# A change to a kernel

A Trainium2 kernel in raw Bass. Each change is traced through the code before it is run; then its result is given, and at the end why.

## The inputs

From the reference program:

~~~python
kernel_name = 'mk_gnn_resnorm_d2_gnn_r8_830ef0'
~~~

The reference program's inputs, by name, type and shape:

~~~text
x: float32 [6250, 64]
src: int32 [200000]
dst: int32 [200000]
edge_type_5: int32 [200000]
edge_weight: float32 [200000]
edge_weight_n2: float32 [200000]
L0_gnn_W0: float32 [5, 64, 64]
L0_gnn_Al0: float32 [5, 64, 64]
L0_gnn_Ar0: float32 [5, 64, 64]
L0_gnn_W1: float32 [5, 64, 64]
L0_gnn_Al1: float32 [5, 64, 64]
L0_gnn_Ar1: float32 [5, 64, 64]
L0_gnn_Wres: float32 [64, 64]
L0_gnn_bres: float32 [64]
L1_gnn_W: float32 [64, 64]
L1_gnn_b: float32 [64]
L1_gnn_deg_coeff: float32 [2]
L1_gnn_coeff_param: float32 [3]
L1_gnn_scale_param: float32 [1]
~~~

## The kernel

This version passes the check below. Parts that the changes do not touch are left out, as marked.

~~~python
from contextlib import ExitStack, contextmanager
import concourse.bass as bass
from concourse import mybir
F32 = mybir.dt.float32
I32 = mybir.dt.int32
ALU = mybir.AluOpType
ACT = mybir.ActivationFunctionType
AX = mybir.AxisListType
DVE, POOL, SP = mybir.EngineType.DVE, mybir.EngineType.Pool, mybir.EngineType.SP
AE = mybir.EngineType.Activation
P = 128
F = 64
T = 5
# ... lines 14 to 19 left out
NT = -(-NODES // P)
# ... lines 21 to 24 left out
JT = 14
ROWLEN = JT * P
ET = ROWS * JT
# ... lines 28 to 32 left out
STRIP = P
# ... lines 34 to 37 left out
RB = 4
HT = JT // 2
SPG = 4
G0 = 42
R1 = (GROUPS - G0) * SPG
# ... lines 43 to 46 left out
BT = 8
# ... lines 48 to 52 left out
A_IDX, A_W, A_BASE, A_REL, A_LO, A_KEY = range(6)
A_DST, A_SRC = A_REL, A_LO
NA = 6
TINY = 1e-30
def take(eng, sem, n=1):
    eng.wait_ge(sem, n).then_inc(sem, -n)
def build(nc, A, out):
    ctx = ExitStack()
    with ctx:
        scopes = []
        def sem(name, keep=False):
            if keep or not scopes:
# ... lines 65 to 69 left out
        def scope():
# ... lines 71 to 73 left out
            sems = sorted(scopes.pop(), key=lambda s: s.num)
# ... lines 75 to 90 left out
        edge = sb("edge", [P, NA, ET + RB * JT])
# ... lines 92 to 110 left out
        tab_l = [nc.dram_tensor(f"messages{l}", [NPAD * T, F], F32) for l in range(2)]
# ... lines 112 to 126 left out
        with scope() as s1, nc.Block() as block:
# ... lines 128 to 133 left out
            off_f = sb("off_f", [P, 2, JT], F32, s1)
# ... lines 135 to 156 left out
            def _(sp):
# ... lines 158 to 160 left out
                for dst, src in ((raw_s, A["src"]), (raw_d, A["dst"]), (raw_t, A["edge_type_5"]),
                                 (row[:, A_W, :], A["edge_weight"]), (row[:, A_BASE, :], A["edge_weight_n2"])):
# ... lines 163 to 177 left out
            def _(pool):
# ... lines 179 to 181 left out
                pool.memset(edge[:, :, ET:ET + RB * JT], 0.0).then_inc(s_idm, 1)
# ... lines 183 to 192 left out
                pool.iota(iota_p[:, :], [[0, 1]], base=NPAD, channel_multiplier=1,
                          allow_small_or_imprecise_dtypes=True).then_inc(s_id, 1)
                pool.iota(iota_f[:, :], [[1, NT * TWIN]], base=0, channel_multiplier=0,
                          allow_small_or_imprecise_dtypes=True).then_inc(s_id, 1)
            @block.scalar
            def _(act):
# ... lines 199 to 210 left out
                for l in range(2):
                    act.wait_ge(s_wt, l + 1)
                    act.activation(wt[l][:, :, :], ps_w[l][0:F, 0:T * F].rearrange("k (t n) -> k t n", t=T), ACT.Copy).then_inc(s_wtc, 1)
                act.wait_ge(s_csm, 1)
                act.activation(csm[:, 0:3], csm[:, 0:3], ACT.Exp, accum_out=csm[:, 3:4]).then_inc(a, 1)
                act.activation(csm[:, 5:6], csm[:, 4:5], ACT.Exp, scale=-1.0).then_inc(a, 1)
                act.wait_ge(a, 2)
                act.activation(csm[:, 6:7], csm[:, 5:6], ACT.Ln, bias=1.0).then_inc(a, 1)
                def copy(i, q):
                    act.activation(xs[q][:, :].rearrange("p (c f) -> p c f", f=F), x_sb[:, bass.ds(i * CH, CH), :], ACT.Copy).then_inc(s_xs, 1)
                def keep(i, q):
                    take(act, s_xturned)
                    for k, m in ((0, 4), (1, CH - 4)):
                        last = act.activation(feat[:, bass.ds(i * (CH * P) + k * 4 * P, m * P)], ps_turn[q][0:F, k * 512:k * 512 + m * P], ACT.Copy)
                    last.then_inc(s_xkept, 1)
                act.wait_ge(s_x, 32)
                chunks(act, copy, keep)
                act.wait_ge(s_xkept, NCH)
                act.wait_ge(s_z, 1)
                act.activation(lg[0:ROWS, :], lg[0:ROWS, :], ACT.Exp, scale=-1.0).then_inc(a, 1)
# ... lines 231 to 233 left out
                for q in range(2):
                    act.sem_inc(s_turn_free[q], 1)
                with act.Fori(0, JT // 2) as i:
                    for q in range(2):
                        take(act, s_turn_free[q])
                        act.activation(turn[0:ROWS, q, :, :], row[0:ROWS, :, bass.ds(i * (2 * P) + q * P, P)], ACT.Copy).then_inc(s_turn_in[q], 1)
            @block.vector
            def _(dve):
# ... lines 242 to 251 left out
                dve.memset(row[tail_row:ROWS, A_W, :], 0.0).then_inc(s_pad, 1)
# ... lines 253 to 285 left out
                dve.tensor_copy(off_i[R, :].rearrange("p (b k) -> p b k", b=2)[:, :, 0:HT], off_f[R, 0, :].rearrange("p (b k) -> p b k", b=2)).then_inc(s_off, 1)
# ... lines 287 to 289 left out
                link(dve.tensor_tensor(key.rearrange("p (j q) -> p j q", q=P), raw_d[R, :].rearrange("p (j q) -> p j q", q=P),
                                       off_f[R, 1, :].rearrange("p (j o) -> p j o", o=1).to_broadcast([ROWS, JT, P]), ALU.subtract))
# ... lines 292 to 307 left out
                link(dve.tensor_tensor(base, base, row[R, A_W, :], ALU.mult))
# ... lines 309 to 317 left out
                for q in range(2):
                    dve.sem_inc(s_turned_free[q], 1)
                with dve.Fori(0, JT // 2) as i:
                    for q in range(2):
                        take(dve, s_turned[q])
                        dve.sem_inc(s_turn_free[q], 1)
                        for h in range(2):
                            last = dve.tensor_copy(edge.ap().rearrange("p a (r j) -> p a r j", j=JT)[:, 3 * h:3 * h + 3, 0:ROWS, bass.ds(2 * i + q, 1)].rearrange("p a r j -> p a (r j)"),
# ... lines 326 to 328 left out
            def _(pe):
# ... lines 330 to 352 left out
                with pe.Fori(0, JT // 2) as i:
# ... lines 354 to 360 left out
        def table_phase(layer):
# ... lines 362 to 364 left out
            with scope() as s2, nc.Block() as block:
# ... lines 366 to 383 left out
                def _(dve):
                    def inputs(i, q):
                        x = feat[:, bass.ds(i * (CH * P), CH * P)]
# ... lines 387 to 419 left out
                def _(sp):
                    rows = tab_l[layer].ap().rearrange("(i p t) f -> p i (t f)", p=P, t=T)
                    def store(i, q):
                        take(sp, s_msg)
                        sp.sem_inc(s_prod_free, 1)
                        sp.dma_start(rows[:, bass.ds(i * CH, CH), :], msg[q][:, :, :]).then_inc(s_out[q], 16)
                    for q in range(2):
                        sp.sem_inc(s_out[q], 16)
# ... lines 428 to 440 left out
                def _(act):
# ... lines 442 to 445 left out
                    def products(i, q):
                        take(act, s_prod_free)
                        for c in range(CH):
                            take(act, s_h)
                            if layer:
                                act.activation(skip[:, bass.ds(i * CH + c, 1), :].rearrange("p c f -> p (c f)"), ps_h[c][:, T * F + natt:ncol], ACT.Copy)
                            act.activation(prod[q][:, c, :], ps_h[c][:, 0:T * F + natt], ACT.Copy).then_inc(s_prod if c == CH - 1 else s_h_free, 1)
                        take(act, s_lk)
                        act.sem_inc(s_h_free, 1)
                        if layer == 0:
                            act.activation(lk[q][:, :, :], lk[q][:, :, :], ACT.Sigmoid).then_inc(s_att, 1)
                        else:
                            act.activation(lk[q][:, :, :], lk[q][:, :, :], ACT.Exp, scale=-1.0).then_inc(s_att, 1)
                    act.sem_inc(s_h_free, CH)
                    act.sem_inc(s_prod_free, 2)
                    chunks(act, inputs, products)
        def general_edges(n):
            with scope() as s5, nc.Block() as block:
# ... lines 464 to 468 left out
                s_pad, s_rows, s_f, s_z, s_zd = (sem(f"g_{k}{n}") for k in ("pad", "rows", "f", "z", "zd"))
                s_in, s_out, s_back = (sem(f"g_{k}{n}") for k in ("in", "out", "back"))
                @block.vector
                def _(dve):
# ... lines 473 to 478 left out
                    with dve.Fori(0, JT) as i:
                        take(dve, s_out)
                        for k, arr in enumerate((A_SRC, A_DST)):
                            last = dve.tensor_copy(edge.ap().rearrange("p a (r j) -> p a r j", j=JT)[:, arr, 0:ROWS, bass.ds(i, 1)].rearrange("p r j -> p (r j)"),
# ... lines 483 to 485 left out
                def _(act):
                    act.wait_ge(s_f, 1)
                    act.sem_inc(s_back, 1)
                    with act.Fori(0, JT) as i:
                        take(act, s_back)
                        act.activation(turn[0:ROWS, :, :], rowf[0:ROWS, :, bass.ds(i * P, P)], ACT.Copy).then_inc(s_in, 1)
                @block.tensor
                def _(pe):
                    with pe.Fori(0, JT) as i:
# ... lines 495 to 511 left out
        def edge_phase(n, tabs, width, key, tables):
            ng = len(tabs)
            with scope() as s3, nc.Block() as block:
                idx = sb(f"idx{n}", [P, 2, ng, BT], I32, s3)
                keyf = sb(f"keyf{n}", [P, 2, BT], F32, s3)
                rows = sb(f"rows{n}", [P, 2, ng, BT, width], F32, s3)
# ... lines 518 to 526 left out
                s_idx = [sem(f"s_idx{n}{q}") for q in range(2)]
                s_idx_free = [sem(f"s_idx_free{n}{q}") for q in range(2)]
                s_got = [sem(f"s_got{n}{q}", True) for q in range(2)]
                s_rows_free = [sem(f"s_rows_free{n}{q}") for q in range(2)]
                s_key, s_wm, s_sum = sem(f"s_key{n}"), sem(f"s_wm{n}"), sem(f"s_sum{n}")
# ... lines 532 to 537 left out
                def _(pool):
                    def gather(q, first=False):
                        take(pool, s_idx[q])
                        if not first:
                            take(pool, s_rows_free[q])
                        for g in range(ng):
                            for k in range(BT):
                                pool.indirect_dma_start(rows[:, q, g, k, :], None, tabs[g][0].ap(),
                                                        bass.IndirectOffsetOnAxis(ap=idx[:, q, g, k:k + 1], axis=0)).then_inc(s_got[q], 16)
                    def scatter(q, done=None):
                        take(pool, s_out)
                        for k in range(BT):
                            if done is not None:
                                pool.wait_ge(s_add[k], done).then_inc(s_out_free[1 - q], 1)
                            pool.indirect_dma_start(tables[k].ap(), bass.IndirectOffsetOnAxis(ap=sidx[:, q, k:k + 1], axis=0),
# ... lines 553 to 568 left out
                def _(act):
                    for q in range(2):
                        act.sem_inc(s_idx_free[q], 1)
                    with act.Fori(0, NB // 2) as i:
                        for q in range(2):
                            take(act, s_idx_free[q])
                            for g in range(ng):
                                last = act.activation(idx[:, q, g, :], edge[:, tabs[g][1], bass.ds(i * (2 * BT) + q * BT, BT)], ACT.Copy)
                            last.then_inc(s_idx[q], 1)
                            act.activation(keyf[:, q, :], edge[:, key, bass.ds(i * (2 * BT) + q * BT, BT)], ACT.Copy).then_inc(s_keyf, 1)
                @block.tensor
                def _(pe):
                    pe.sem_inc(s_key_free, 1)
                    with pe.Fori(0, NB // 2) as i:
                        for q in range(2):
# ... lines 584 to 589 left out
                            take(pe, s_wm)
# ... lines 591 to 594 left out
                def _(dve):
# ... lines 596 to 598 left out
                    for q in range(2):
                        dve.sem_inc(s_out_free[q], BT)
                    with dve.Fori(0, NB // 2) as i:
                        for q in range(2):
                            at = i * (2 * BT) + q * BT
                            take(dve, s_key)
                            kq = keyf[:, q, :].rearrange("p (k o) -> p k o", o=1).to_broadcast([P, BT, P])
                            link(dve.tensor_tensor(same[:, :, :], ps_key[:, :].rearrange("p (k c) -> p k c", k=BT), kq, ALU.is_equal))
                            dve.sem_inc(s_key_free, 1)
                            low = lower[:, :].rearrange("p (o c) -> p o c", o=1).to_broadcast([P, BT, P])
                            link(dve.tensor_tensor(before[:, :, :], same[:, :, :], low, ALU.mult))
                            link(dve.tensor_reduce(dup[:, 0, :], before[:, :, :], AX.X, ALU.max))
                            spare = iota_p[:, 0:1].to_broadcast([P, BT])
                            link(dve.tensor_tensor(dup[:, 1, :], spare, keyf[:, q, :], ALU.subtract))
                            link(dve.tensor_tensor(dup[:, 2, :], dup[:, 1, :], dup[:, 0, :], ALU.mult))
                            take(dve, s_out_free[q], BT)
                            link(dve.tensor_tensor(sidx[:, q, :], dup[:, 2, :], keyf[:, q, :], ALU.add))
                            dve.wait_ge(s_got[q], i * (16 * BT * ng) + 16 * BT * ng).then_inc(s_idx_free[q], 1)
                            if n < 2:
                                wq = edge[:, A_W, bass.ds(at, BT)].rearrange("p (k o) -> p k o", o=1).to_broadcast([P, BT, F])
                                dve.tensor_tensor(wmsg[:, :, :], rows[:, q, 0, :, :], wq, ALU.mult).then_inc(s_wm, 1)
                            else:
                                link(dve.tensor_tensor(wmsg[:, :, :], rows[:, q, 0, :, 0:F], rows[:, q, 1, :, 0:F], ALU.mult))
                                link(dve.tensor_reduce(sc[:, 0, :], wmsg[:, :, :], AX.X, ALU.add))
                                link(dve.tensor_tensor(sc[:, 1, :], rows[:, q, 0, :, F], rows[:, q, 1, :, F], ALU.mult))
                                link(dve.tensor_scalar(sc[:, 1, :], sc[:, 1, :], EPS_SIM, None, ALU.max))
                                link(dve.reciprocal(sc[:, 2, :], sc[:, 1, :]))
                                link(dve.tensor_tensor(sc[:, 0, :], sc[:, 0, :], sc[:, 2, :], ALU.mult))
                                link(dve.tensor_scalar(sc[:, 3, :], sc[:, 0, :], 0.0, coeff[:, 0:1], ALU.max, ALU.mult))
                                link(dve.tensor_scalar(sc[:, 4, :], sc[:, 0, :], 0.0, coeff[:, 1:2], ALU.min, ALU.mult))
                                link(dve.tensor_tensor(sc[:, 3, :], sc[:, 3, :], sc[:, 4, :], ALU.add))
                                link(dve.tensor_tensor(sc[:, 5, :], sc[:, 3, :], edge[:, A_BASE, bass.ds(at, BT)], ALU.mult))
                                cq = sc[:, 5, :].rearrange("p (k o) -> p k o", o=1).to_broadcast([P, BT, F])
                                dve.tensor_tensor(wmsg[:, :, :], rows[:, q, 1, :, 0:F], cq, ALU.mult).then_inc(s_wm, 1)
                            take(dve, s_sum)
                            dve.sem_inc(s_rows_free[q], 1)
                            dve.tensor_copy(outm[:, q, :, :], ps_sum[:, :].rearrange("p (k f) -> p k f", k=BT)).then_inc(s_out, 1)
        def general_sums(n):
            with scope() as s6, nc.Block() as block:
                buf = [sb(f"gbuf{n}{k}", [P, NT, F], F32, s6) for k in range(2)]
                s_load, s_used, v = [sem(f"s_load{n}{k}") for k in range(2)], sem(f"s_used{n}"), sem(f"v_sums{n}")
                @block.sync
                def _(sp):
                    for k in range(BT):
                        if k >= 2:
                            sp.wait_ge(s_used, k - 1)
                        sp.dma_start(buf[k % 2][:, :, :], sums[n][k].ap()[0:NPAD, :].rearrange("(i p) f -> p i f", p=P)).then_inc(s_load[k % 2], 16)
                @block.vector
                def _(dve):
                    for k in range(BT):
                        dve.wait_ge(s_load[k % 2], 16 * (k // 2 + 1))
                        if k:
                            dve.wait_ge(s_used, k)
                            dve.tensor_tensor(acc[:, :, :], acc[:, :, :], buf[k % 2][:, :, :], ALU.add).then_inc(s_used, 1)
                        else:
                            dve.tensor_copy(acc[:, :, :], buf[0][:, :, :]).then_inc(s_used, 1)
                for other in (block.scalar, block.tensor, block.gpsimd):
                    other(lambda eng: eng.sem_inc(v, 1))
        def general_path(n):
            general_edges(n)
            tabs = [(tab_l[n], A_IDX)] if n < 2 else [(tab_g, A_SRC), (tab_g, A_DST)]
            edge_phase(n, tabs, F if n < 2 else F + 1, A_DST if n < 2 else A_SRC, sums[n])
            general_sums(n)
        def fast_path(l):
            rows_it, sept_it = ((16, 24), (8, 8))[l]
            sept0, slot0 = ((0, 0), (G0 * SPG, G0 + 1))[l]
            tile0 = sept0 * HT
            tiles_it = sept_it * HT
            begin = [u * tiles_it // rows_it for u in range(rows_it + 1)]
            starts = {begin[u]: u for u in range(rows_it)}
            ends = {begin[u + 1] - 1: u for u in range(rows_it)}
            with scope() as s8, nc.Block() as block:
                KB = 4
                AHEAD = KB - 1
                strip = [sb(f"strip{l}{k}", [P, NT, STRIP], F32, s8) for k in range(2)]
                turned = [sb(f"turned{l}{k}", [P, 4 * P], F32, s8) for k in range(2)]
                idx = sb(f"fidx{l}", [P, RB, JT], I32, s8)
                rows = sb(f"frows{l}", [P, RB, JT, F], F32, s8)
                hot = sb(f"hot{l}", [P, 2, JT, WIN], F32, s8)
                hot_lo = sb(f"hot_lo{l}", [P, 2, HT, P], F32, s8)
                hot_key = sb(f"hot_key{l}", [P, KB, NT * TWIN], F32, s8)
                zcol = sb(f"zcol{l}", [P, 1], F32, s8)
                ps_sum = psum(f"fps_sum{l}", [P, 512], s8)
                ps_iota = psum(f"fps_iota{l}", [P, 512], s8)
                ps_b = [psum(f"fps_b{l}{k}", [P, 512], s8) for k in range(KB)]
# ... lines 684 to 690 stand in the diff
                s_t, s_t_free, s_piece = (fs(n) for n in ("t", "t_free", "piece"))
                v, v_agg, s_zc, s_iota = fs("v"), fs("v_agg"), fs("zc"), fs("iota")
                PIECES = [list(range(k, min(k + 4, NT))) for k in range(0, NT, 4)]
                PER = [PIECES[0:4], PIECES[4:8], PIECES[8:12], PIECES[12:13]]
                def side(k, piece):
                    return (piece[0] // 4 + (1 - k) * len(PIECES)) % 2
                @block.gpsimd
                def _(pool):
                    for q in range(RB):
                        pool.sem_inc(s_rows_free[q], 1)
                    with pool.Fori(0, LOOPS) as i:
                        for u in range(rows_it):
                            q = u % RB
                            take(pool, s_idx[q])
                            take(pool, s_rows_free[q])
                            for k in range(JT):
                                pool.indirect_dma_start(rows[:, q, k, :], None, tab_l[l].ap(),
                                                        bass.IndirectOffsetOnAxis(ap=idx[:, q, k:k + 1], axis=0)).then_inc(s_got[q], 16)
                @block.scalar
# ... lines 710 to 723 stand in the diff
                        indices(u, u)
                    for j in range(2):
                        act.sem_inc(s_stored[j], 16)
                    act.wait_ge(s_zc, 1)
                    zero(strip[0][:, :, :], NT).then_inc(s_zeroed[0], 1)
# ... lines 729 to 742 stand in the diff
                def _(sp):
                    def store(slot, k):
                        for n, piece in enumerate(PIECES):
                            take(sp, s_piece)
                            if n == len(PIECES) - 1:
                                sp.sem_inc(s_zeroed[k], 1)
                            a, b = piece[0], piece[-1] + 1
                            j = side(k, piece)
                            sp.dma_start(adj.ap()[bass.ds(slot, 1), :, a * P:b * P].rearrange("o w n -> (o w) n"), turned[j][:, 0:(b - a) * P]).then_inc(s_stored[j], 16)
                    with sp.Fori(0, LOOPS) as i:
                        for j in range(sept_it // SPG):
                            store(i * (sept_it // SPG) + (j + slot0), 1 - j % 2)
                    store(LOOPS * (sept_it // SPG) + slot0, 1)
                @block.tensor
                def _(pe):
                    def turn(k, piece):
                        if piece[0] == 0:
                            take(pe, s_full[k])
                        take(pe, s_t_free)
                        for n, hi in enumerate(piece):
                            last = pe.transpose(ps_t[side(k, piece)][:, n * P:(n + 1) * P], strip[k][:, hi, :], ident[:, :])
                        last.then_inc(s_t, 1)
                    def sum_row(u):
                        take(pe, s_wm)
                        for k in range(JT):
                            last = pe.matmul(ps_sum[0:F, 0:WIN], rows[:, u % RB, k, :], hot[:, u % 2, k, :], start=(k == 0), stop=(k == JT - 1))
                        last.then_inc(s_agg, 1)
                    pe.sem_inc(s_t_free, 2)
                    with pe.Fori(0, LOOPS) as i:
                        for s in range(sept_it):
                            todo = list(PER[s % SPG])
                            for k in range(HT):
                                n = s * HT + k
                                take(pe, s_key)
                                pe.matmul(ps_b[n % KB][:, 0:NT * TWIN], hot_lo[:, s % 2, k, :], hot_key[:, n % KB, :], start=True, stop=True).then_inc(s_b, 1)
                                if starts.get(n, 0) > 0:
                                    sum_row(starts[n] - 1)
                                if todo and (k % 2 == 1 or k == HT - 1):
                                    turn(1 - s // SPG % 2, todo.pop(0))
                        sum_row(rows_it - 1)
                    for u in range(4):
                        for piece in PER[u]:
                            turn(1, piece)
                @block.vector
                def _(dve):
                    dve.memset(zcol[:, :], 0.0).then_inc(s_zc, 1)
                    dve.tensor_copy(ps_iota[:, 0:P], iota_f[:, 0:P]).then_inc(s_iota, 1)
                    dve.wait_ge(s_iota, 1)
                    dve.memset(feat[:, :], 0.0).then_inc(v_agg, 1)
                    dve.sem_inc(v, 1)
                    windows = {}
                    def per_edge(array, at, n, width):
                        return edge[:, array, bass.ds(at, n)].rearrange("p (k o) -> p k o", o=1).to_broadcast([P, n, width])
                    def one_hot(out_ap, array, at, n, width):
                        return dve.tensor_tensor(out_ap, ps_iota[:, 0:width].rearrange("p (o c) -> p o c", o=1).to_broadcast([P, n, width]),
                                                 per_edge(array, at, n, width), ALU.is_equal)
                    def key(i, n):
                        at = i * tiles_it + (n + tile0)
                        dve.tensor_scalar(hot_key[:, n % KB, :], iota_f[:, :], edge[:, A_KEY, bass.ds(at, 1)], edge[:, A_BASE, bass.ds(at, 1)],
                                          ALU.is_equal, ALU.mult).then_inc(s_key, 1)
                    def add_sums(u):
                        take(dve, s_agg)
                        dve.sem_inc(s_rows_free[u % RB], 1)
                        take(dve, v_agg)
                        part = feat[:, bass.ds(windows[u], WIN)]
                        dve.tensor_tensor(part, part, ps_sum[0:F, 0:WIN], ALU.add).then_inc(v_agg, 1)
                    one_hot(hot_lo[:, 0, :, :], A_LO, tile0, HT, P)
                    for n in range(AHEAD):
                        key(0, n)
                    with dve.Fori(0, LOOPS) as i:
                        for s in range(sept_it):
                            _, offv = nc.values_load_multi_w_load_instructions(offs[0:1, bass.ds(i * (sept_it * 8) + (s + sept0) * 8, HT)], engines=[DVE], min_val=0, max_val=STRIP - TWIN, skip_runtime_bounds_check_because="the windows were checked")
                            one_hot(hot_lo[:, (s + 1) % 2, :, :], A_LO, i * tiles_it + ((s + 1) * HT + tile0), HT, P)
                            st = s // SPG % 2
                            if s % SPG == 0:
                                take(dve, s_zeroed[st])
                            for k in range(HT):
                                n = s * HT + k
                                if n in starts:
                                    u = starts[n]
                                    row = i * rows_it + u
                                    _, (windows[u],) = nc.values_load_multi_w_load_instructions(firsts[0:1, bass.ds(2 * row, 1)], engines=[DVE], min_val=0, max_val=NODES - 1, skip_runtime_bounds_check_because="the windows were checked")
                                take(dve, s_b)
                                take(dve, v)
                                part = strip[st][:, :, bass.ds(offv[k], TWIN)]
                                dve.tensor_tensor(part, part, ps_b[n % KB][:, 0:NT * TWIN].rearrange("p (h w) -> p h w", w=TWIN), ALU.add).then_inc(v, 1)
                                key(i, n + AHEAD)
                                if n - 2 in starts:
                                    u = starts[n - 2]
                                    one_hot(hot[:, u % 2, :, :], A_REL, (i * rows_it + u) * JT, JT, WIN)
                                if starts.get(n - 3, 0) > 0:
                                    add_sums(starts[n - 3] - 1)
                                if s % SPG == SPG - 1 and k == HT - 1:
# ... lines 836 to 845 stand in the diff
        def last_rows():
            CB, NA, LAG = 4, 4, 3
            OWN = 6
            first_row, n_rows = R1, ROWS - R1
            before = [0] + READY[:-1]
            units, visits, first_of = [], [], []
            for c in range(NCH):
                first_of.append(len(units))
                for b in range(2 * c + 2):
                    ps = range(before[c] if b < 2 * c else 0, READY[c])
                    visits.append((b, len(units), len(units) + len(ps) - 1))
                    units += [(b, p) for p in ps]
            first_of.append(len(units))
            visit_of = {u: k for k, (b, lo, hi) in enumerate(visits) for u in range(lo, hi + 1)}
            again = {}
            for k, (b, lo, hi) in enumerate(visits):
                again[k] = [j for j in range(k) if visits[j][0] == b]
            STEPS = ["back", "ln", "std", "ln2", "xt0", "xk0", "xt1", "xk1", "wh", "skip", "store", "nrm", "unit", "ut0", "uk0", "ut1", "uk1", "win", "load"]
            needs = [max(0, 16 * (c + 1) + 1 - first_row) if c < NCH - 1 else n_rows for c in range(NCH)]
            plan, shared = [], {}
            chain = [(c, step) for c in range(NCH) for step in STEPS]
            done, todo_u = 0, 0
            def some(n, rows_added):
                nonlocal done, todo_u
                for _ in range(n):
                    for _ in range(2):
                        if done < len(chain) and rows_added >= needs[chain[done][0]]:
                            plan.append(("fin",) + chain[done])
                            done += 1
                    if todo_u < first_of[done // len(STEPS)]:
                        plan.append(("unit", todo_u))
                        todo_u += 1
            plan.append(("hot", 0))
            for r in range(n_rows):
                if r + 1 < n_rows:
                    plan.append(("hot", r + 1))
                some(OWN - 1, r)
                plan.append(("sum", r))
                some(1, r)
                plan.append(("add", r))
            alone = todo_u
            while done < len(chain) or todo_u < len(units):
                some(1, n_rows)
            on_pool = [u for u in range(alone, len(units)) if (u - alone) % 2 == 1]
            plan += [("unit", u) for u in range(len(units), len(units) + LAG + 2)]
            count = {}
            by = [0, 0]
            for u in range(len(units)):
                k = int(u in on_pool)
                by[k] += 1
                count[u] = (k, by[k])
            with ExitStack() as s4, scope() as s12, nc.Block() as block:
                unit_t = sb("unit_t", [P, NGPAD], F32, s4)
                wh_g = sb("wh_g", [P, GROUPS, F], F32, s4)
                unit_g = sb("unit_g", [P, PAIRS, STRIP], F32, s4)
                pos = sb("pos", [P, 2, 2, SB], F32, s4)
                idx = sb("lidx", [P, RB, JT], I32, s4)
                rows = sb("lrows", [P, RB, JT, F], F32, s4)
                hot = sb("lhot", [P, 2, JT, WIN], F32, s4)
                t1 = sb("t1", [P, CH, F], F32, s4)
                t2 = sb("t2", [P, CH, F], F32, s4)
                both = sb("both", [P, CH * P], F32, s4)
                nrm = sb("nrm", [P, NT], F32, s4)
                low = sb("low", [P, 2], F32, s4)
                adj_x = sb("adj_x", [P, 2, SB], F32, s4)
                con_x = sb("con_x", [P, 2, SB], F32, s4)
                spare_e = edge.ap()[:, A_LO:A_KEY + 1, :].rearrange("p a e -> p (a e)")
                spare_a = acc.ap().rearrange("p i f -> p (i f)")
                adj_b = [spare_e[:, k * 2 * SB:(k + 1) * 2 * SB].rearrange("p (g n) -> p g n", g=2) for k in range(NA - 1)] + [adj_x[:, :, :]]
                con = [spare_a[:, k * 2 * SB:(k + 1) * 2 * SB].rearrange("p (g n) -> p g n", g=2) for k in range(CB - 1)] + [con_x[:, :, :]]
                stage_u = both[:, :].rearrange("p (c a f) -> p c a f", c=CH, a=2)
                xt = both[0:F, :]
                out_t = sums_t
                ps_sum = psum("l_sum", [P, 512], s4)
                ps_h = psum("l_h", [P, 512], s4)
                ps_c = [psum(f"l_c{k}", [P, 2, 512], s4) for k in range(2)]
                ps_o = [psum(f"l_o{k}", [P, 512], s4) for k in range(2)]
                def ls(name):
                    return sem(f"l_{name}")
                s_idx, s_idx_free, s_rows_free = ([ls(f"{n}{q}") for q in range(RB)] for n in ("idx", "idx_free", "rows_free"))
                s_got = [sem(f"l_got{q}", True) for q in range(RB)]
                s_hot, s_agg, s_add = (ls(n) for n in ("hot", "agg", "add"))
# ... lines 928 to 933 left out
                s_zero, s_wz, s_tab, s_min, s_minT, v = (ls(n) for n in ("zero", "wz", "tab", "min", "minT", "v"))
# ... lines 935 to 947 left out
                def _(pool):
                    for q in range(RB):
                        pool.sem_inc(s_rows_free[q], 1)
                    with pool.Fori(0, n_rows // RB):
                        for q in range(RB):
                            take(pool, s_idx[q])
                            take(pool, s_rows_free[q])
                            for k in range(JT):
                                pool.indirect_dma_start(rows[:, q, k, :], None, tab_l[1].ap(),
                                                        bass.IndirectOffsetOnAxis(ap=idx[:, q, k:k + 1], axis=0)).then_inc(s_got[q], 16)
# ... lines 958 to 960 left out
                def _(sp):
# ... lines 962 to 970 left out
                    for event in plan:
# ... lines 972 to 976 left out
                        elif event[0] == "fin":
# ... lines 978 to 985 left out
                            elif step == "load":
                                sp.wait_ge(s_tab, 16 * (c + 1))
                                for g in groups_of(c):
                                    at = nc.values_load(firsts[0:1, 4 * g + 1:4 * g + 2], engines=[SP], min_val=0, max_val=NODES - 1, skip_runtime_bounds_check_because="dst is below the number of nodes")
                                    sp.dma_start(wh_g[:, g:g + 1, :], wh_rows.ap()[bass.ds(at, STRIP), :].rearrange("p (o f) -> p o f", o=1)).then_inc(s_whg[c], 16)
                    sp.wait_ge(s_whg[NCH - 1], 16 * len(groups_of(NCH - 1)))
                @block.tensor
                def _(pe):
# ... lines 994 to 1017 left out
                    def sum_row(r):
# ... lines 1019 to 1021 left out
                        pe.wait_ge(s_got[r % RB], (r // RB + 1) * JT * 16).then_inc(s_idx_free[r % RB], 1)
                        for k in range(JT):
                            last = pe.matmul(ps_sum[0:F, 0:WIN], rows[:, r % RB, k, :], hot[:, r % 2, k, :], start=(k == 0), stop=(k == JT - 1))
# ... lines 1025 to 1074 left out
                def _(act):
                    def indices(r):
                        act.activation(idx[:, r % RB, :], edge[:, A_IDX, (first_row + r) * JT:(first_row + r + 1) * JT], ACT.Copy).then_inc(s_idx[r % RB], 1)
                    def unit_kept(c, half):
                        lo, n = HALF[half]
                        at = (c * CH + lo) * P
                        act.activation(unit_t[:, at:at + n * P], ps_h[:, 0:n * P], ACT.Copy).then_inc(s_uk, 1)
                    for r in range(RB):
                        indices(r)
                    for event in plan:
                        if event[0] == "unit":
                            u = event[1]
                            if u < len(units):
                                act.wait_ge(s_c, u + 1)
                                act.activation(pos[:, u % 2, :, :], ps_c[u % 2][:, :, 0:SB], ACT.Relu, scale=coeff[:, 4:5]).then_inc(s_pos, 1)
                        elif event[0] == "add":
                            r = event[1]
                            if r + RB < n_rows:
                                take(act, s_idx_free[r % RB])
                                indices(r + RB)
                        elif event[0] == "fin":
# ... lines 1096 to 1099 left out
                            elif step in ("xk0", "xk1"):
# ... lines 1101 to 1103 left out
                                act.activation(xt[:, lo * P:(lo + n) * P], ps_h[0:F, 0:n * P], ACT.Copy).then_inc(s_xk, 1)
# ... lines 1105 to 1113 left out
                            elif step == "win":
                                act.wait_ge(s_uk, 2 * c + 2)
                                for g in groups_of(c):
                                    h, p = g % 2, g // 2
                                    at = nc.values_load(firsts[0:1, 4 * g + 1:4 * g + 2], engines=[AE], min_val=0, max_val=NODES - 1, skip_runtime_bounds_check_because="dst is below the number of nodes")
                                    act.activation(unit_g[h * F:(h + 1) * F, p, :], unit_t[h * F:(h + 1) * F, bass.ds(at, STRIP)], ACT.Copy).then_inc(s_win, 1)
                @block.vector
                def _(dve):
# ... lines 1122 to 1138 left out
                    def weights(r):
                        if r >= 2:
                            dve.wait_ge(s_agg, r - 1)
                        for j in range(JT):
                            at = (first_row + r) * JT + j
                            last = dve.tensor_scalar(hot[:, r % 2, j, :], iota_f[:, 0:WIN], edge[:, A_REL, at:at + 1], edge[:, A_W, at:at + 1], ALU.is_equal, ALU.mult)
                        last.then_inc(s_hot, 1)
                    def add_sums(r):
# ... lines 1147 to 1149 left out
                        dve.sem_inc(s_rows_free[r % RB], 1)
                        if r:
                            dve.wait_ge(s_add, r)
                        part = feat[:, bass.ds(window, WIN)]
# ... lines 1154 to 1222 left out
        def turn_back(name, cols, k, eye, own=False):
            with scope() as s9, nc.Block() as block:
# ... lines 1225 to 1228 left out
                def _(pool):
                    pool.sem_inc(s_sp, 1)
# ... lines 1231 to 1237 left out
                def _(act):
                    def keep(i, q):
                        take(act, s_out)
                        act.activation(acc[:, bass.ds(i * CH, CH), :], ps[q][:, 0:CH * F].rearrange("p (c f) -> p c f", f=F), ACT.Copy).then_inc(s_free, 1)
                    chunks(act, nothing, keep)
                @block.vector
                def _(dve):
                    def copy(i, q):
                        take(dve, s_free)
                        dve.tensor_copy(stage[q][0:k, :], cols[0:k, bass.ds(i * (CH * P), CH * P)]).then_inc(s_in, 1)
                    dve.sem_inc(s_free, 2)
# ... lines 1249 to 1262 left out
        def turn_in():
            with scope() as s15, nc.Block() as block:
# ... lines 1265 to 1268 left out
                def _(pool):
                    pool.sem_inc(s_sp, 1)
# ... lines 1271 to 1274 left out
                def _(act):
                    with act.Fori(0, NT) as i:
                        take(act, s_out)
                        act.activation(feat[:, bass.ds(i * P, P)], ps[:, :], ACT.Copy).then_inc(s_free, 1)
                @block.vector
                def _(dve):
                    dve.sem_inc(s_free, 1)
                    with dve.Fori(0, NT) as i:
                        take(dve, s_free)
                        dve.tensor_copy(ti[:, :], acc[:, bass.ds(i, 1), :].rearrange("p o f -> p (o f)")).then_inc(s_in, 1)
# ... lines 1285 to 1306 left out
        def normalise():
            with scope() as s11, nc.Block() as block:
              v, s_var, s_std = sem("v_n1"), sem("s_var1"), sem("s_std1")
              s_stage, s_turned, s_xt, s_wh, s_sq, s_nrm, s_pad = (sem(f"n_{k}") for k in ("stage", "turned", "xt", "wh", "sq", "nrm", "pad"))
# ... lines 1311 to 1314 left out
              ps_t = psum("ps_t2", [P, 2, 512], s11)
# ... lines 1316 to 1322 left out
              def _(sp):
                  sp.sem_inc(s_other, 1)
              @block.scalar
              def _(act):
                  def turned(i, q):
                      take(act, s_turned)
                      for k, m in ((0, 4), (1, CH - 4)):
                          last = act.activation(xt[q][0:F, k * 4 * P:(k * 4 + m) * P], ps_t[0:F, k, 0:m * P], ACT.Copy)
# ... lines 1331 to 1333 left out
                  chunks(act, turned, nothing)
# ... lines 1335 to 1337 left out
              def _(pe):
                  def turn(i, q):
                      take(pe, s_stage)
                      for c in range(CH):
                          last = pe.matmul(ps_t[0:F, c // 4, c % 4 * P:(c % 4 + 1) * P], stage[q][:, c * F:(c + 1) * F], ident[:, :], start=True, stop=True)
# ... lines 1343 to 1351 left out
              def _(dve):
# ... lines 1353 to 1355 left out
                  def copy(i, q):
                      dve.tensor_copy(stage[q][:, :].rearrange("p (c f) -> p c f", f=F), x_sb[:, bass.ds(i * CH, CH), :]).then_inc(s_stage, 1)
                  def bias(i, q):
                      take(dve, s_wh)
                      dve.tensor_tensor(skip[:, bass.ds(i * CH, CH), :], ps_h[q][:, 0:CH * F].rearrange("p (c f) -> p c f", f=F),
# ... lines 1361 to 1392 left out
        with nc.Else():
            with scope() as s16, nc.Block() as block:
# ... lines 1395 to 1405 left out
                for other in (block.scalar, block.tensor, block.gpsimd):
                    other(lambda eng: eng.sem_inc(s_o, 1))
            general_path(2)
            with scope() as _, nc.Block() as block:
# ... lines 1410 to 1414 left out
                for other in (block.scalar, block.tensor, block.gpsimd, block.sync):
                    other(lambda eng: eng.sem_inc(s_o, 1))
# ... lines 1417 to 1456 left out
~~~

## The check

Each version is built for the chip and then run in the instruction-level simulator with its race detector on. The run must end, and the outputs must be finite and agree with the reference within bounds. A version can fail by a data race, a semaphore race, a deadlock, NaN or inf, wrong values, a read of memory that it has not written, or a refusal by the build. The simulator fills memory that was never written with NaN and refuses most reads of bytes that still belong to an earlier tile.

## Change 1, to the kernel above

~~~diff
--- before.py
+++ after.py
@@ -684,7 +684,7 @@
                 ps_t = [psum(f"fps_t{l}{k}", [P, 512], s8) for k in range(2)]
                 def fs(name):
                     return sem(f"f{l}_{name}")
-                s_idx, s_idx_free, s_rows_free = ([fs(f"{n}{q}") for q in range(RB)] for n in ("idx", "idx_free", "rows_free"))
+                s_idx, s_rows_free = ([fs(f"{n}{q}") for q in range(RB)] for n in ("idx", "rows_free"))
                 s_got = [sem(f"f{l}_got{q}", True) for q in range(RB)]
                 s_wm, s_agg, s_key, s_b = (fs(n) for n in ("wm", "agg", "key", "b"))
                 s_full, s_zeroed, s_stored = ([fs(f"{n}{k}") for k in range(2)] for n in ("full", "zeroed", "stored"))
@@ -710,14 +710,13 @@
                 def _(act):
                     def zero(part, n):
                         return act.activation(part, zcol[:, 0:1].rearrange("p (a b) -> p a b", a=1).to_broadcast([P, n, STRIP]), ACT.Copy)
-                    def pieces(k, u):
-                        for piece in PER[u]:
-                            a, b = piece[0], piece[-1] + 1
-                            j = side(k, piece)
-                            take(act, s_t)
-                            take(act, s_stored[j], 16)
-                            act.activation(turned[j][:, 0:(b - a) * P], ps_t[j][:, 0:(b - a) * P], ACT.Copy).then_inc(s_t_free, 1)
-                            zero(strip[k][:, a:b, :], b - a).then_inc(s_piece, 1)
+                    def keep(k, piece):
+                        a, b = piece[0], piece[-1] + 1
+                        j = side(k, piece)
+                        take(act, s_t)
+                        take(act, s_stored[j], 16)
+                        act.activation(turned[j][:, 0:(b - a) * P], ps_t[j][:, 0:(b - a) * P], ACT.Copy).then_inc(s_t_free, 1)
+                        zero(strip[k][:, a:b, :], b - a).then_inc(s_piece, 1)
                     def indices(u, row):
                         act.activation(idx[:, u % RB, :], edge[:, A_IDX, bass.ds(row * JT, JT)], ACT.Copy).then_inc(s_idx[u % RB], 1)
                     for u in range(RB):
@@ -729,14 +728,20 @@
                     zero(strip[1][:, :, :], NT).then_inc(s_full[1], 1)
                     with act.Fori(0, LOOPS) as i:
                         for s in range(sept_it):
-                            pieces(1 - s // SPG % 2, s % SPG)
+                            todo = list(PER[s % SPG])
                             for n in range(s * HT, (s + 1) * HT):
+                                if todo and (n % HT % 2 == 1 or n % HT == HT - 1):
+                                    keep(1 - s // SPG % 2, todo.pop(0))
                                 if n in ends:
                                     u = ends[n]
-                                    take(act, s_idx_free[u % RB])
+                                    act.wait_ge(s_got[u % RB], i * (rows_it // RB * JT * 16) + (u // RB + 1) * JT * 16)
                                     indices(u, i * rows_it + (u + RB))
+                                    for k in range(JT):
+                                        last = act.activation(rows[:, u % RB, k, :], rows[:, u % RB, k, :], ACT.Copy, scale=edge[:, A_W, bass.ds((i * rows_it + u) * JT + k, 1)])
+                                    last.then_inc(s_wm, 1)
                     for u in range(4):
-                        pieces(1, u)
+                        for piece in PER[u]:
+                            keep(1, piece)
                     for j in range(2):
                         take(act, s_stored[j], 16)
                 @block.sync
@@ -836,10 +841,6 @@
                                     take(dve, v)
                                     dve.sem_inc(s_full[st], 1)
                                     dve.sem_inc(v, 1)
-                                if n in ends:
-                                    u = ends[n]
-                                    dve.wait_ge(s_got[u % RB], i * (rows_it // RB * JT * 16) + (u // RB + 1) * JT * 16).then_inc(s_idx_free[u % RB], 1)
-                                    dve.tensor_tensor(rows[:, u % RB, :, :], rows[:, u % RB, :, :], per_edge(A_W, (i * rows_it + u) * JT, JT, F), ALU.mult).then_inc(s_wm, 1)
                         add_sums(rows_it - 1)
                     take(dve, v_agg)
                     take(dve, v)
~~~

### Trace

1. The diff, hunk by hunk.
   - Semaphores: the four `s_idx_free` of `fast_path` go; `s_idx` and `s_rows_free` stay.
   - ScalarE helper: `pieces(k, u)` becomes `keep(k, piece)`, one piece per call; same `s_t`, `s_stored`, `turned`, `ps_t`, `s_t_free`, `strip`, `s_piece`.
   - ScalarE loop: `keep` is spread over tiles; at `n in ends` it waits on `s_got`, reloads `idx[:, u % RB]`, scales `rows[:, u % RB]` in 14 activations, and increments `s_wm`. The tail calls `keep` per piece.
   - VectorE loop: the wait on `s_got`, the `s_idx_free` increment, and the `rows` multiply with `s_wm` are removed.

2. Names. The printed users of `s_idx_free` in `fast_path` were ScalarE's take and VectorE's increment, both removed. GpSimd uses `s_idx`, `s_rows_free` and `s_got`. `last_rows` builds its own list from `ls`. No dangling name shows.

3. Constants. For l=0: `rows_it` 16, `sept_it` 24, HT 7, so `tiles_it` = 168, `begin[u] = u * 168 // 16`, and `ends` holds 9, 20, 30, ..., 167. For l=1: 8 rows over 56 tiles, spacing 7. In layer 1 each `ends` tile is the k=6 tile of a sept.

4. Does ScalarE scale rows that have landed? `act.wait_ge(s_got[u % RB], i * (rows_it // RB * JT * 16) + (u // RB + 1) * JT * 16)`: u=0, i=0 gives 224 = 14 gathers of 16. u=5 gives 448 on slot 1; u=15 gives 896 on slot 3; trip i=1, u=0 gives 896+224 = 1120. Slot q sees four rounds of 224 per trip. The next round cannot add early, since GpSimd takes `s_idx[q]`, which `indices` raises only after this wait. The total is exact, so intermediate counts cannot satisfy it. For l=1 the factor is 2·224 = 448, matching two rounds per trip.

5. Is `idx[:, u % RB]` overwritten while a gather reads it? The wait covers full completion of all 14 gathers of that slot, and `indices` follows on the same engine. The VectorE hop was only a relay. Closed.

6. Can GpSimd's next gather overwrite `rows[q]` during the scaling or the matmul? It needs `take(pool, s_rows_free[q])`, raised in `add_sums(u)` after `take(dve, s_agg)`. PE raises `s_agg` on its last matmul, after `take(pe, s_wm)`, which ScalarE raises on the fourteenth scaling. The Trainium skill states ScalarE's queue is strict FIFO; the fourteen writes hit disjoint columns and the last carries the increment. The chain holds.

7. The removed VectorE instruction did more than weight: its `s_wm` also followed `one_hot(hot[:, u % 2, ...])` on VectorE, so it told PE that `hot` was ready. Now `s_wm` comes from ScalarE, which knows nothing of `hot`. Does anything else order PE's read of `hot` behind that write?
   - VectorE at tile n runs `key(i, n + AHEAD)` and then, `if n - 2 in starts`, the `one_hot`. For row u of layer 1 that is tile 7u+2, just after key(7u+5). The next key, 7u+6, comes at tile 7u+3, after the `one_hot`.
   - In layer 1 PE runs `sum_row(u)`, the last row aside, at tile 7(u+1), after `take(pe, s_key)` for tile 7u+7. That take needs one more increment than key(7u+6) supplies, and both keys follow the `one_hot`. For u=0: `hot` written at tile 2 after key 5, PE has taken keys 0 to 7. Middle, u=8 of layer 0: written at tile 86 after key 89, PE has taken through 94.
   - Last, u=15: written at tile 159 after key 162. `sum_row(rows_it - 1)` runs after tile 167, whose key came at tile 164, after the `one_hot`. Margin is five keys. For l=1, u=7: written at 51 after key 54; PE has taken key 55: margin one key, yet ordered.
   - Is a later key's completion proof that the earlier `one_hot` landed? Both are VectorE, strict FIFO by the Trainium skill, and the same chain already carries `hot_lo`, whose only signal is the `s_key` of following keys. Closed.

8. Reverse hazard: does VectorE overwrite `hot[u % 2]` while PE reads row u-2? `add_sums(u-2)` takes `s_agg` at tile `begin[u - 1] + 3`, before the `one_hot` at `begin[u] + 2`. Across trips `add_sums(rows_it - 1)` sits inside the Fori after the s loop. Closed.

9. Piece order. PE turns `if todo and (k % 2 == 1 or k == HT - 1)`: k=1, 3, 5, 6; ScalarE uses the same test on n % HT, with the same `PER[s % SPG]` and side. PER lengths 4, 4, 4, 1 give 13 pieces. The tail runs the same 13 on both. `s_t`, `s_stored` and `s_piece` keep their sequence.

10. Do the new waits close a cycle? ScalarE at n = `begin[u + 1] - 1` does any `keep` due there, then waits for gather u, then raises `s_wm`.
    - Such a `keep` needs PE's turn at that tile or earlier, which precedes `sum_row(u)`, so PE is not waiting for this `s_wm` there. PE's earlier `sum_row(u-1)` uses an `s_wm` ScalarE raised already.
    - Gather u needs `add_sums(u-4)`, at tile `begin[u - 3] + 3`, whose sum used an older `s_wm`.
    - VectorE's `take(dve, s_zeroed[st])` needs the thirteenth piece, kept at s%4=3, k=1; ScalarE's rows before it are all earlier. `s_full` is raised at tile 6 of s%4=3, and PE turns that strip from the next sept's k=1. For u=0 the first takes use the initial `s_full[1]`.
    No cycle appears.

11. Strip zeroing: `keep` takes `s_t` before zeroing, so PE has read the strip; SP raises `s_zeroed` after the last `s_piece`. Unchanged in strength.

12. Operand legality. Copy on ScalarE with an in-place [128, 64] fp32 SBUF operand and `scale` a [128, 1] pointer: the Trainium skill gives ACTIVATE per-partition pointer scale. `edge[:, A_W, bass.ds(..., 1)]` is such a column; the passing code has `scale=coeff[:, 4:5]`, and dynamic offsets on pointer scalars appear in `key`. In-place element-for-element raises no overlap shift. Column index for i=0, u=15, k=13 is 223, inside ET. Scaling by column (row, k) equals the removed `per_edge(A_W, ...)` product.

13. End of phase: `indices` runs RB rows ahead into `edge` padding of `RB * JT`, as allocated; the surplus `s_idx` is left as earlier.

14. Weighing. The riskiest new access is PE's read of `hot` without VectorE's `s_wm`; the `take(pe, s_key)` ahead of `sum_row(u)` closes it, with `key` for tile `begin[u] + 6` already after the `one_hot`. Small doubt remains over the builder's treatment of a register-offset scale on Copy. The forecast is a pass.

Verdict before the run: it passes the check (chance of passing: 84 in 100).

### Result

The version failed with a data race.

~~~text
PsumBankConflict: PSUM bank conflict (core 0): PE WRITE(fps_sum1) and the earlier DVE READ(fps_sum1) both use PSUM bank 0, partitions 0-31, and nothing orders them: the earlier instruction is DVE instruction #3127 and engine PE is only synchronized with DVE instructions through #3126.
Prior Instruction I-14448 : DVE TensorTensor out=[dt.float32@sums_t_set:R[DVE_tmp_14451][[6352, 64], [1, 80]]] in=[dt.float32@sums_t_set:R[DVE_tmp_14451][[6352, 64], [1, 80]], dt.float32@fps_sum1_set:[[512, 64], [1, 80]]] op=AluOpType.add  update:S[f1_v_agg]++1
Current Instruction I-12849 :  PE Matmult out=[dt.float32@fps_sum1_set:[[512, 64], [1, 80]]] in=[dt.float32@hot1_set+1120:[[2240, 128], [1, 80]], dt.float32@frows1_set+2688:[[3584, 128], [1, 64]]] start_tensor_calc=True stop_tensor_calc=False tile_size=(128, 64) tile_position=(0, 0) 
~~~

## Trying a fix

PE writes `fps_sum1` while DVE #3127, the `add` of `add_sums`, still may read it; PE knows DVE only through #3126. `hot1_set+1120` and `frows1_set+2688` are slots 1 and 3, fitting row 7, the last of eight. VectorE at tile 52 issues `key(i, n + AHEAD)`, key 55, then `add_sums(6)`. PE enters `sum_row(rows_it - 1)` after key 55 and ScalarE's `s_wm`; the removed multiply at tile 55 had carried the read's completion. Earlier rows are safe: key 7u+7 follows `add_sums(u - 1)`. With `l=0`, key 111 and `add_sums(14)` at tile 108 have the same gap. A repair can put a signal PE takes behind the read. Issuing the key after `add_sums` does so in both layers without restoring DVE's `s_wm`.

~~~diff
--- before.py
+++ after.py
@@ -832,5 +832,4 @@
                                 part = strip[st][:, :, bass.ds(offv[k], TWIN)]
                                 dve.tensor_tensor(part, part, ps_b[n % KB][:, 0:NT * TWIN].rearrange("p (h w) -> p h w", w=TWIN), ALU.add).then_inc(v, 1)
-                                key(i, n + AHEAD)
                                 if n - 2 in starts:
                                     u = starts[n - 2]
@@ -838,4 +837,5 @@
                                 if starts.get(n - 3, 0) > 0:
                                     add_sums(starts[n - 3] - 1)
+                                key(i, n + AHEAD)
                                 if s % SPG == SPG - 1 and k == HT - 1:
                                     take(dve, v)
~~~

Key 55, or 111 in layer 0, now follows the `ps_sum` read, and PE takes it before the last `sum_row`. The new risk is a cycle: key 7u+6 now waits for `s_agg` of row u-1. PE issues that sum at tile 7u, and VectorE has already taken `s_b` for tile 7u+3, so no later key is needed. Counts and slots stay the same. A second fault hidden by the first is the remaining doubt. Chance of passing: 88 in 100.

The patched version passed the check.

The run confirms the order as built and simulated; the patched version was not run on a chip. It cures the fault in layer 1: key 55, the last that PE takes before the final `sum_row`, now follows the read of `ps_sum`. Earlier rows did not need the move, and there the key of the tile that holds `add_sums` now also waits for `s_agg`. What the try says of layer 0 is wrong. With `((16, 24), (8, 8))[l]`, layer 0 has 24 septs and 168 tiles, and its last row starts at tile 157. There `add_sums(14)` is at tile 160, and PE enters the last `sum_row` after key 167, which VectorE issues at tile 164. Layer 0 had no such gap and did not need the move.

## Why change 1 failed

The rule is in the message and in the Trainium skill's page on PSUM: two engines that use one bank and quadrant need an order between them. Before the change, VectorE raised `s_wm` after the previous row's `add_sums`, so `take(pe, s_wm)` also released `ps_sum`. ScalarE never waits for that read. A chip could raise `PSUM_COLLISION` or add wrong sums.

The trace in hindsight. Step 7 went wrong. It asked what else the removed `s_wm` had ordered, but answered only for `hot`: "`s_wm` also followed `one_hot(hot[:, u % 2, ...])`". The same increment followed `add_sums(u - 1)`. No step visited the reuse of `ps_sum`; step 6 followed `s_agg` only as far as `rows`.

The last-row count in step 7, key 55 against a `one_hot` after key 54, is right for `hot`. It does not carry to `add_sums`, which stood one tile later and after that tile's key. `if starts.get(n - 3, 0) > 0`, together with `sum_row(rows_it - 1)` outside the tile loop, showed this. Step 14 therefore named the wrong access as the riskiest. The message names only layer 1, which fits the constants: only there is the last row 7 tiles long, so that its last key is issued in the tile of `add_sums`. In layer 0 the last row has 11 tiles, and four more keys follow that read.

To carry over. When a semaphore's increment moves to another engine, list every buffer the consumer touches after that wait, including a single PSUM bank it overwrites, and recount the substitute ordering separately for the last row, which is handled outside the tile loop, with each layer's own constants.
